# A change to a kernel

A Trainium2 kernel in raw Bass. Each change is traced through the code before it is run; then its result is given, and at the end why.

## The inputs

From the reference program:

~~~python
kernel_name = 'mk_adj_preln_d4_adj_r2_1f9b5d'
~~~

The reference program's inputs, by name, type and shape:

~~~text
x: float32 [16, 512, 256]
adj: float32 [16, 512, 512]
nodemask: bool [16, 512]
L0_gnn_W1: float32 [512, 256]
L0_gnn_b1: float32 [512]
L0_gnn_gamma: float32 [512]
L0_gnn_beta: float32 [512]
L0_gnn_W2: float32 [256, 512]
L0_gnn_b2: float32 [256]
L1_gnn_W_qkv: float32 [256, 1536]
L1_gnn_W_out: float32 [512, 256]
L1_gnn_b_out: float32 [256]
L2_gnn_w: float32 [256, 256]
L2_gnn_a: float32 [256]
L3_gnn_W: float32 [256, 512]
~~~

## The kernel

This version passes the check below. Parts that the changes do not touch are left out, as marked.

~~~python
from contextlib import ExitStack
import concourse.bass as bass
from concourse import mybir
F32 = mybir.dt.float32
F16 = mybir.dt.float16
U8 = mybir.dt.uint8
ALU = mybir.AluOpType
ACT = mybir.ActivationFunctionType
AX_X = mybir.AxisListType.X
P = 128
BATCHES = 16
NODES = 512
NT = NODES // P
D = 256
FD = D // P
DH = 512
HD = DH // P
HEADS = 8
DIM_HEAD = 64
PAIRS = HEADS // 2
EPS_LN = 1e-5
EPS_DEG = 1e-6
MIX = 0.33
TANH_RANGE = 8.0
LEAK = 0.1
MASKED = 1e30
TINY = 1.2e-38
BANKS = 3
def front_tasks():
    t4 = range(NT)
    tasks = [("load_adj",), ("mask",), ("hmat",), ("ln0",)]
    tasks += [("ht", t) for t in t4]
    tasks += [("dn",), ("h0",)]
    tasks += [("gexp", t) for t in t4]
    tasks += [("m", t) for t in t4]
    tasks += [("u", f) for f in range(FD)]
    tasks += [("w1", t) for t in t4]
    tasks += [("ln1",), ("pad",), ("ln1_apply",)]
    tasks += [("gt", h) for h in range(HD)]
    tasks += [("z", t) for t in t4]
    tasks += [("m2", t) for t in t4]
    tasks += [("x1", t) for t in t4]
    tasks += [("ln2",), ("pad",), ("h1",)]
    tasks += [("h1t", f) for f in range(FD)]
    for p in range(PAIRS):
        tasks += [("qk", p, 0), ("qk", p, 1), ("stack", p)]
    return [("F",) + t for t in tasks]
def back_tasks():
    t4 = range(NT)
    tasks = [("deg",)]
    tasks += [("at", t) for t in t4]
    tasks += [("lnb2",), ("pad",), ("h2",), ("sb",)]
    tasks += [("h2t", f) for f in range(FD)]
    tasks += [("y", t) for t in t4]
    tasks += [("pair_exp", t) for t in t4]
    tasks += [("pad",), ("pad",)]
    tasks += [("o2", t) for t in t4]
    tasks += [("lnb3",), ("pad",), ("h3",)]
    tasks += [("h3t", f) for f in range(FD)]
    tasks += [("zp", t) for t in t4]
    tasks += [("agg", t) for t in t4]
    tasks += [("store",)]
    return [("B",) + t for t in tasks]
def attention_ticks():
    tiles = HEADS * NT
    ticks = []
    for g in range(tiles + 3):
        tick = []
        if g < tiles:
            tick.append(("A", "score", g))
        if 1 <= g <= tiles:
            tick.append(("A", "norm", g - 1))
        if 2 <= g <= tiles + 1:
            tick.append(("A", "turn", g - 2))
        if g >= 3 and (g - 3) % NT == NT - 1:
            tick.append(("A", "pv", (g - 3) // NT))
        ticks.append(tick)
    return ticks
def spread(a, b):
    out, i, j = [], 0, 0
    while i < len(a) or j < len(b):
        if j >= len(b) or (i < len(a) and i * len(b) <= j * len(a)):
            out.append(a[i])
            i += 1
        else:
            out.append(b[j])
            j += 1
    return out
def body_order(with_front, with_back):
    head = [("A", "v", t) for t in range(NT)]
    if with_back:
        head += [("B", "load_adj")] + [("B", "wo", t) for t in range(NT)]
    if with_front:
        head += [("F", "load_x")]
    rest = spread(front_tasks() if with_front else [], back_tasks() if with_back else [])
    ticks = attention_ticks()
    order, done = list(head), 0
    for n, tick in enumerate(ticks):
        order += tick
        upto = len(rest) * (n + 1) // len(ticks)
        order += rest[done:upto]
        done = upto
    return order
BANK_USES = {"ht", "dn", "m", "u", "w1", "gt", "z", "m2", "x1", "h1t", "qk", "v",
             "wo", "at", "sb", "h2t", "y", "o2", "h3t", "zp", "agg"}
class Batch:
    def __init__(self, turn, offset):
        self.turn, self.offset = turn, offset
    def exists(self):
        return not isinstance(self.turn, int) or 2 * self.turn + self.offset >= 0
    def before(self, n=1):
        return Batch(self.turn, self.offset - n)
    @property
    def index(self):
        return self.turn * 2 + self.offset
    @property
    def slot(self):
        return self.offset % 2
    def nth(self, per, k):
        return self.turn * (2 * per) + (self.offset * per + k)
def parts(fori):
    yield {"F": Batch(0, 0)}, [("F", "load_x")] + front_tasks()
    yield {"F": Batch(0, 1), "A": Batch(0, 0)}, body_order(True, False)
    with fori(0, (BATCHES - 2) // 2) as turn:
        for k in (1, 2):
            yield ({"F": Batch(turn, k + 1), "A": Batch(turn, k), "B": Batch(turn, k - 1)},
                   body_order(True, True))
    yield {"A": Batch(0, BATCHES - 1), "B": Batch(0, BATCHES - 2)}, body_order(False, True)
    yield {"B": Batch(0, BATCHES - 1)}, ([("B", "load_adj")] + [("B", "wo", t) for t in range(NT)]
                                         + back_tasks())
def walk(fori, handlers, start_part=None):
    for batches, order in parts(fori):
        if start_part:
            start_part(batches, order)
        for n, (stage, name, *where) in enumerate(order):
            if name != "pad" and (stage, name) in handlers:
                handlers[stage, name](batches[stage], *where)
def gnn_kernel(nc, x, adj, nodemask, W1, b1, gamma, beta, W2, b2, Wqkv, Wout, bout, w, a, W3, out):
    with ExitStack() as ctx:
        def sb(name, shape, dt=F32):
            return ctx.enter_context(nc.sbuf_tensor(name, shape, dt))
        def sem(name):
            return ctx.enter_context(nc.semaphore(name))
        ident = sb("ident", [P, P])
        ident16 = sb("ident16", [P, P], F16)
        ones = sb("ones", [P, P])
        half_power = sb("half_power", [P, NT])
        eps_tile = sb("eps_tile", [P, NT])
        minus_one = sb("minus_one", [P, NT])
        w1t = sb("w1t", [P, FD, DH])
        w2t = sb("w2t", [P, HD, D])
        wqk = sb("wqk", [P, 2, FD, DH])
        wv = sb("wv", [P, FD, DH])
        wo = sb("wo", [P, PAIRS, D])
        wl2 = sb("wl2", [P, FD, D])
        w3t = sb("w3t", [P, FD, 2 * D])
        b1row = sb("b1row", [P, DH])
        b2row = sb("b2row", [P, D])
        boutrow = sb("boutrow", [P, D])
        warow = sb("warow", [P, D])
        gcol = sb("gcol", [P, HD])
        bcol = sb("bcol", [P, HD])
        wacol = sb("wacol", [P, FD])
        adjf = sb("adjf", [P, 2, NT, NODES])
        hmat = sb("hmat", [P, NT, NODES], F16)
        htm = sb("htm", [P, NT, NODES], F16)
        SPLIT = 2 * D + 2
        hz = sb("hz", [P, NT, SPLIT], F16)
        mm = sb("mm", [P, NT, 2, D], F16)
        colf = sb("colf", [P, FD, NODES])
        rbuf = sb("rbuf", [P, NT, DH])
        xs = sb("xs", [P, 2, NT, D])
# ... lines 173 to 183 left out
        binv = sb("binv", [P, NT])
# ... lines 185 to 213 left out
        bank = [ctx.enter_context(nc.psum_tensor(f"bank{i}", [P, 512], F32)) for i in range(BANKS)]
        psS = [ctx.enter_context(nc.psum_tensor(f"psS{i}", [P, 512], F32)) for i in range(2)]
        psT = [ctx.enter_context(nc.psum_tensor(f"psT{i}", [P, 512], F32)) for i in range(2)]
        psO = ctx.enter_context(nc.psum_tensor("psO", [P, 512], F32))
# ... lines 218 to 230 left out
        ready = {n: sem(f"{n}_ready") for n in sorted(BANK_USES | {"score", "turn", "pv"})}
        by_act = {n: sem(f"{n}_act") for n in ("ht", "m", "u", "gt", "z", "m2", "h1t", "qk", "v",
                                              "turn", "pv", "at", "sb", "h2t", "y", "h3t", "zp")}
        by_dve = {n: sem(f"{n}_dve") for n in ("dn", "m", "w1", "z", "m2", "x1", "qk", "v", "score",
                                              "turn", "pv", "wo", "o2", "agg")}
# ... lines 236 to 248 left out
        LNS = ("ln0", "ln1", "ln2", "lnb2", "lnb3")
# ... lines 250 to 275 left out
        def use_number(name, where):
            if name == "qk":
                return 2 * where[0] + where[1] + 1
            if name == "sb":
                return 4
            return (where[0] if where else 0) + 1
        sp_went = sem("sp_went")
        dve_went = sem("dve_went")
        current = {}
        def bank_uses(order):
            return [task for task in order if task[1] in BANK_USES]
        def note_part(batches, order):
            current["uses"] = bank_uses(order)
        def bank_of(b, name, *where):
            n = next(i for i, task in enumerate(current["uses"]) if task[1:] == (name,) + where)
            return bank[n % BANKS][:]
        block = ctx.enter_context(nc.Block())
        @block.sync
        def _(sp):
# ... lines 295 to 312 left out
            def load_adj(b):
# ... lines 314 to 320 left out
                elif b.before(1).exists():
# ... lines 322 to 324 left out
                    sp.sem_inc(sp_went, 1)
                sp.dma_start(adjf[:, b.slot], adj[b.index].rearrange("(t p) c -> p t c", p=P)).then_inc(adj_in, 16)
                sp.dma_start(wcol[:], adj[b.index, 0, :].rearrange("(t p) -> p t", p=P),
                             allow_slow_non_contiguous=True).then_inc(adj_in, 16)
                sp.dma_start(mcol8[:], nodemask[b.index].rearrange("(t p) -> p t", p=P),
                             allow_slow_non_contiguous=True).then_inc(mask_in, 16)
                sp.dma_start(mrow8[:], nodemask[b.index].partition_broadcast(P)).then_inc(mask_in, 16)
            def load_x(b):
                if b.before(2).exists():
                    sp.wait_ge(by_dve["wo"], b.before(2).nth(4, 4))
                    sp.sem_inc(sp_went, 1)
                sp.dma_start(xs[:, b.slot], x[b.index].rearrange("(t p) d -> p t d", p=P)).then_inc(x_in, 16)
            def stack(b, p):
                sp.wait_ge(by_act["qk"], b.nth(8, 2 * p + 2))
                sp.sem_inc(sp_went, 1)
                sp.wait_ge(by_dve["qk"], b.nth(8, 2 * p + 2))
                sp.sem_inc(sp_went, 1)
                if b.before().exists():
                    sp.wait_ge(ready["score"], b.before().nth(32, 8 * p + 8))
                    sp.sem_inc(sp_went, 1)
                for e in range(2):
# ... lines 346 to 351 left out
            def load_adjb(b):
                if b.before().exists():
                    sp.wait_ge(ready["agg"], b.before().nth(4, 4))
                    sp.sem_inc(sp_went, 1)
                sp.dma_start(adjb[:], adj[b.index].rearrange("(t p) c -> p t c", p=P)).then_inc(adjb_in, 16)
            def store(b):
                sp.wait_ge(by_dve["agg"], b.nth(4, 4))
                sp.sem_inc(sp_went, 1)
                sp.wait_ge(sum_done, b.nth(4, 4))
                sp.sem_inc(sp_went, 1)
                sp.dma_start(out[b.index].rearrange("(t p) d -> p t d", p=P), hb[:]).then_inc(out_stored, 16)
# ... lines 363 to 366 left out
        def _(pool):
# ... lines 368 to 378 left out
            def ln_scales(name, chain):
                def scales(b):
# ... lines 381 to 387 left out
                    pool.tensor_tensor(vpe[:, chain], moments[:, chain, :, 0], rstd[:, chain],
                                       ALU.mult).then_inc(ln_scale[name], 1)
                    pool.wait_ge(ln_scale[name], b.nth(4, 3))
                    pool.tensor_tensor(nmr[:, chain], vpe[:, chain], minus_one[:],
                                       ALU.mult).then_inc(ln_scale[name], 1)
                return scales
            def h0(b):
                pool.wait_ge(h0_done, b.nth(4, 4))
                pool.tensor_tensor(xs[:, b.slot], xs[:, b.slot], hrow[:], ALU.add).then_inc(xh_done, 1)
                pool.wait_ge(h0_high, b.nth(1, 1))
                pool.tensor_tensor(hz[:, :, D + 2:], hrow[:], hz[:, :, 0:D], ALU.subtract).then_inc(h0_low, 1)
                pool.wait_ge(xh_done, b.nth(2, 1))
                pool.tensor_tensor(xs[:, b.slot], xs[:, b.slot],
                                   b2row[:].unsqueeze(1).to_broadcast([P, NT, D]), ALU.add).then_inc(xh_done, 1)
            def gexp(b, t):
                tile = adjf[:, b.slot, t, :]
                pool.wait_ge(gexp_done, b.nth(4, t + 1))
                pool.wait_ge(hmat_done, b.nth(1, 1))
                pool.tensor_tensor(tile, tile, colf[:, t % 2, :], ALU.add).then_inc(gadd_done, 1)
                pool.wait_ge(gadd_done, b.nth(8, 2 * t + 1))
                pool.wait_ge(mask_done, b.nth(4, 4))
                pool.tensor_tensor(tile, tile, mrow[:], ALU.mult).then_inc(gadd_done, 1)
                pool.wait_ge(gadd_done, b.nth(8, 2 * t + 2))
                pool.tensor_tensor(tile, tile, mcol[:, t:t + 1].to_broadcast([P, NODES]),
                                   ALU.mult).then_inc(shared_done, 1)
            def h1(b):
                pool.wait_ge(h1_done, b.nth(4, 4))
                pool.tensor_tensor(xs[:, b.slot], xs[:, b.slot],
                                   boutrow[:].unsqueeze(1).to_broadcast([P, NT, D]), ALU.add).then_inc(xbias_done, 1)
            def pair_exp(b, t):
                pool.wait_ge(pexp_done, b.nth(4, t + 1))
                pool.wait_ge(by_act["at"], b.nth(4, t + 1))
                pool.tensor_tensor(th[:, t, :], th[:, t, :], adjb[:, t, :], ALU.mult).then_inc(pair_done, 1)
            walk(pool.Fori, {("F", "ln0"): ln_scales("ln0", 0), ("F", "h0"): h0, ("F", "gexp"): gexp,
                             ("F", "ln1"): ln_scales("ln1", 0), ("F", "ln2"): ln_scales("ln2", 0),
# ... lines 423 to 425 left out
        def _(act):
# ... lines 427 to 433 left out
            def ht(b, t):
                act.wait_ge(ready["ht"], b.nth(4, t + 1))
                act.activation(htm[:, t, :], bank_of(b, "ht", t).bitcast(F16)[:, 0:NODES], ACT.Copy)\
                    .then_inc(by_act["ht"], 1)
            def h0(b):
                act.wait_ge(ln_scale["ln0"], b.nth(4, 4))
                act.wait_ge(x_in, b.nth(16, 16))
                for t in range(NT):
                    act.activation(hrow[:, t, :], xs[:, b.slot, t, :], ACT.Relu, bias=nmr[:, 0, t:t + 1],
                                   scale=rstd[:, 0, t:t + 1]).then_inc(h0_done, 1)
            def gexp(b, t):
                act.wait_ge(adj_in, b.nth(32, 32))
                if t == 0 and b.before().exists():
                    act.wait_ge(ready["v"], b.before().nth(4, 4))
                if t >= 2:
                    act.wait_ge(gadd_done, b.nth(8, 2 * (t - 2) + 1))
                act.activation(colf[:, t % 2, :], adjf[:, b.slot, t, :], ACT.Exp, scale=-1.0).then_inc(gexp_done, 1)
            def m(b, t):
                act.wait_ge(binv_done, b.nth(8, 2 * t + 2))
                act.activation(mm[:, t, 0, :], bank_of(b, "m", t)[:, 0:D], ACT.Copy,
                               scale=binv[:, t:t + 1]).then_inc(by_act["m"], 1)
            def u(b, f):
                act.wait_ge(ready["u"], b.nth(2, f + 1))
                act.wait_ge(gadd_done, b.nth(8, 7))
                act.activation(colf[:, f, :], bank_of(b, "u", f), ACT.Copy).then_inc(by_act["u"], 1)
            def w1(b, t):
                act.wait_ge(by_dve["w1"], b.nth(4, t + 1))
                act.activation(rbuf[:, t, :], rbuf[:, t, :], ACT.Relu).then_inc(relu_done, 1)
            def ln1_apply(b):
                act.wait_ge(ln_scale["ln1"], b.nth(4, 4))
                for t in range(NT):
                    act.activation(rbuf[:, t, :], rbuf[:, t, :], ACT.Identity, bias=nmr[:, 0, t:t + 1],
                                   scale=rstd[:, 0, t:t + 1]).then_inc(g1_done, 1)
            def gt(b, h):
                act.wait_ge(ready["gt"], b.nth(4, h + 1))
                act.activation(rbuf[:, :, h * P:(h + 1) * P],
                               bank_of(b, "gt", h).rearrange("p (t n) -> p t n", t=NT), ACT.Identity,
                               bias=bcol[:, h:h + 1], scale=gcol[:, h:h + 1]).then_inc(by_act["gt"], 1)
            def z(b, t):
                act.wait_ge(ready["z"], b.nth(4, t + 1))
                act.activation(hz[:, t, 0:D], bank_of(b, "z", t)[:, 0:D], ACT.Copy).then_inc(by_act["z"], 1)
            def m2(b, t):
                act.wait_ge(ready["m2"], b.nth(4, t + 1))
                act.activation(mm[:, t, 0, :], bank_of(b, "m2", t)[:, 0:D], ACT.Copy,
                               scale=binv[:, t:t + 1]).then_inc(by_act["m2"], 1)
            def h1(b):
                act.wait_ge(ln_scale["ln2"], b.nth(4, 4))
                for t in range(NT):
                    act.activation(hrow[:, t, :], xs[:, b.slot, t, :], ACT.Relu, bias=nmr[:, 0, t:t + 1],
                                   scale=rstd[:, 0, t:t + 1]).then_inc(h1_done, 1)
            def h1t(b, f):
                act.wait_ge(ready["h1t"], b.nth(2, f + 1))
                act.activation(colf[:, f, :], bank_of(b, "h1t", f), ACT.Copy).then_inc(by_act["h1t"], 1)
            def qk(b, p, c):
                act.wait_ge(ready["qk"], b.nth(8, 2 * p + c + 1))
                if p >= 2:
                    act.wait_ge(stack_in[p - 2], b.nth(128, 128))
                elif b.before().exists():
                    act.wait_ge(stack_in[p + 2], b.before().nth(128, 128))
                act.activation(nat[:, p % 2, 2 * c, :], bank_of(b, "qk", p, c), ACT.Copy).then_inc(by_act["qk"], 1)
            def v(b, t):
                act.wait_ge(ready["v"], b.nth(4, t + 1))
                act.activation(vs[:, t, :, 0, :], bank_of(b, "v", t).rearrange("p (h d) -> p h d", h=HEADS),
                               ACT.Copy).then_inc(by_act["v"], 1)
            def score(b, g):
                act.wait_ge(nbias_done, b.nth(32, g + 1))
                if g >= NT:
                    act.wait_ge(attn_done, b.nth(32, g - NT + 1))
                elif b.before().exists():
                    act.wait_ge(attn_done, b.before().nth(32, 32 - NT + g + 1))
                act.activation(sm[:, g % NT, :], sm[:, g % NT, :], ACT.Exp, bias=nbias[:, g % NT:g % NT + 1],
                               scale=escale[:, b.slot, g % NT:g % NT + 1],
                               accum_out=esum[:, g % NT:g % NT + 1]).then_inc(exp_done, 1)
            def turn(b, g):
                act.wait_ge(ready["turn"], b.nth(32, g + 1))
                h, t = g // NT, g % NT
                if h >= 2:
                    act.wait_ge(ready["pv"], b.nth(8, h - 1))
                act.activation(pt[:, h % 2, 0, :, t * P:(t + 1) * P],
                               psT[g % 2][:].rearrange("p (j n) -> p j n", j=NT), ACT.Copy).then_inc(by_act["turn"], 1)
            def pv(b, h):
                act.wait_ge(ready["pv"], b.nth(8, h + 1))
                if h >= 1:
                    act.wait_ge(by_dve["pv"], b.nth(8, h))
                elif b.before().exists():
                    act.wait_ge(by_dve["pv"], b.before().nth(8, 8))
                act.activation(otmp[:], psO[DIM_HEAD:P, :], ACT.Copy).then_inc(by_act["pv"], 1)
            def at(b, t):
                act.wait_ge(ready["at"], b.nth(4, t + 1))
                act.wait_ge(deg_step, b.nth(3, 1))
                act.activation(adjb[:, t, :], bank_of(b, "at", t), ACT.Copy).then_inc(by_act["at"], 1)
            def h2(b):
                act.wait_ge(ln_scale["lnb2"], b.nth(4, 4))
                if b.before().exists():
                    act.wait_ge(out_stored, b.before().nth(16, 16))
                for t in range(NT):
                    act.activation(hb[:, t, :], xb[:, t, :], ACT.Relu, bias=nmr[:, 1, t:t + 1],
                                   scale=rstd[:, 1, t:t + 1]).then_inc(h2_done, 1)
            def sb_(b):
                act.wait_ge(ready["sb"], b.nth(1, 1))
                for j in range(NT):
                    act.activation(th[:, :, j * P:(j + 1) * P],
                                   bank_of(b, "sb").rearrange("p (t n) -> p t n", t=NT), ACT.Tanh,
                                   bias=sj8[:, j:j + 1], scale=1.0 / TANH_RANGE).then_inc(by_act["sb"], 1)
            def h2t(b, f):
                act.wait_ge(ready["h2t"], b.nth(2, f + 1))
                act.activation(hbt[:, f, :], bank_of(b, "h2t", f), ACT.Copy).then_inc(by_act["h2t"], 1)
            def y(b, t):
                act.wait_ge(ready["y"], b.nth(4, t + 1))
                if b.before().exists():
                    act.wait_ge(by_dve["agg"], b.before().nth(4, 4))
                act.activation(yz[:, t, 0:D], bank_of(b, "y", t)[:, 0:D], ACT.Copy).then_inc(by_act["y"], 1)
            def pair_exp(b, t):
                act.wait_ge(leaky_done, b.nth(4, t + 1))
                act.activation(th[:, t, :], th[:, t, :], ACT.Exp, scale=TANH_RANGE).then_inc(pexp_done, 1)
            def h3(b):
                act.wait_ge(ln_scale["lnb3"], b.nth(4, 4))
                act.wait_ge(sj_done, b.nth(5, 4))
                for t in range(NT):
                    act.activation(hb[:, t, :], xb[:, t, :], ACT.Relu, bias=nmr[:, 1, t:t + 1],
                                   scale=rstd[:, 1, t:t + 1]).then_inc(h3_done, 1)
            def h3t(b, f):
                act.wait_ge(ready["h3t"], b.nth(2, f + 1))
                act.activation(hbt[:, f, :], bank_of(b, "h3t", f), ACT.Copy).then_inc(by_act["h3t"], 1)
            def zp(b, t):
                act.wait_ge(ready["zp"], b.nth(4, t + 1))
                act.activation(yz[:, t, 0:D], bank_of(b, "zp", t)[:, 0:D], ACT.Copy).then_inc(by_act["zp"], 1)
                act.activation(hb[:, t, :], bank_of(b, "zp", t)[:, D:], ACT.Copy).then_inc(by_act["zp"], 1)
            walk(act.Fori, {
                ("F", "ht"): ht, ("F", "h0"): h0, ("F", "gexp"): gexp, ("F", "m"): m, ("F", "u"): u,
# ... lines 564 to 569 left out
        def _(dve):
# ... lines 571 to 576 left out
            for f in range(FD):
                dve.tensor_scalar(hb[:, f, 0:P], ident[:], wacol[:, f:f + 1], None, ALU.mult).then_inc(s_wa, 1)
            dve.wait_ge(s_wturn, FD + HD + 2 * FD + 1)
            dve.tensor_copy(warow[:], bank[2][:, 0:D]).then_inc(s_wready, 1)
            def mask(b):
                dve.wait_ge(mask_in, b.nth(32, 32))
                if b.before(2).exists():
                    dve.wait_ge(exp_done, b.before(2).nth(32, 32))
                dve.tensor_copy(mrow[:], mrow8[:]).then_inc(mask_done, 1)
                dve.tensor_copy(mcol[:], mcol8[:]).then_inc(mask_done, 1)
                dve.wait_ge(mask_done, b.nth(4, 2))
                dve.tensor_scalar(mbias[:, b.slot], mrow[:], 1.0, MASKED, ALU.subtract, ALU.mult).then_inc(mask_done, 1)
                dve.tensor_scalar(escale[:, b.slot], mcol[:], DIM_HEAD ** -0.5, None, ALU.mult).then_inc(mask_done, 1)
            def hmat_(b):
                dve.wait_ge(adj_in, b.nth(32, 32))
                dve.tensor_scalar(hmat[:], adjf[:, b.slot], 0.0, None, ALU.not_equal).then_inc(hmat_done, 1)
                dve.tensor_copy(wcol2[:, :, 0], wcol[:]).then_inc(wcol_done, 1)
                dve.wait_ge(wcol_done, b.nth(2, 1))
                dve.tensor_tensor(wcol2[:, :, 1], wcol[:], wcol2[:, :, 0], ALU.subtract).then_inc(wcol_done, 1)
            def norm(name, chain, source, arrived):
                def moments_of(b):
                    arrived(b)
                    for t in range(NT):
                        dve.bn_stats(stats[:, chain, t, :], source(b)[:, t, :]).then_inc(ln_stats[name], 1)
                    for t in range(NT):
                        dve.wait_ge(ln_stats[name], b.nth(4, t + 1))
                        dve.sem_inc(dve_went, 1)
                        dve.bn_aggr(moments[:, chain, t, :], stats[:, chain, t, :]).then_inc(ln_moments[name], 1)
                return moments_of
            def dn(b):
                dve.wait_ge(ready["dn"], b.nth(1, 1))
                dve.reduce_sum(dsum[:], bank_of(b, "dn")[:, 0:2 * NT].rearrange("p (t c) -> p t c", c=2), AX_X)\
                    .then_inc(by_dve["dn"], 1)
                dve.wait_ge(by_dve["dn"], b.nth(1, 1))
                dve.tensor_scalar(dpos[:], dsum[:], 0.0, None, ALU.is_gt).then_inc(dn_step, 1)
                dve.tensor_scalar(dinv[:], dsum[:], TINY, None, ALU.max).then_inc(dn_step, 1)
                dve.wait_ge(dn_step, b.nth(4, 2))
                dve.reciprocal(dinv[:], dinv[:]).then_inc(dn_step, 1)
                dve.wait_ge(dn_step, b.nth(4, 3))
                dve.tensor_tensor(dinv[:], dinv[:], dpos[:], ALU.mult).then_inc(dn_step, 1)
            def h0(b):
                dve.wait_ge(h0_done, b.nth(4, 4))
                dve.tensor_copy(hz[:, :, 0:D], hrow[:]).then_inc(h0_high, 1)
            def m(b, t):
                dve.wait_ge(ready["m"], b.nth(4, t + 1))
                dve.tensor_scalar(binv[:, t:t + 1], bank_of(b, "m", t)[:, D:D + 1], 1.0, None, ALU.max)\
                    .then_inc(binv_done, 1)
                dve.wait_ge(binv_done, b.nth(8, 2 * t + 1))
                dve.reciprocal(binv[:, t:t + 1], binv[:, t:t + 1]).then_inc(binv_done, 1)
                dve.wait_ge(by_act["m"], b.nth(4, t + 1))
                dve.scalar_tensor_tensor(mm[:, t, 1, :], bank_of(b, "m", t)[:, 0:D], binv[:, t:t + 1],
                                         mm[:, t, 0, :], ALU.mult, ALU.subtract).then_inc(by_dve["m"], 1)
            def w1(b, t):
                dve.wait_ge(ready["w1"], b.nth(4, t + 1))
                dve.wait_ge(dn_step, b.nth(4, 4))
                dve.scalar_tensor_tensor(rbuf[:, t, :], bank_of(b, "w1", t), dinv[:, t:t + 1], b1row[:],
                                         ALU.mult, ALU.add).then_inc(by_dve["w1"], 1)
            def z(b, t):
                dve.wait_ge(by_act["z"], b.nth(4, t + 1))
                dve.tensor_tensor(hz[:, t, D + 2:], bank_of(b, "z", t)[:, 0:D], hz[:, t, 0:D], ALU.subtract)\
                    .then_inc(by_dve["z"], 1)
            def m2(b, t):
                dve.wait_ge(by_act["m2"], b.nth(4, t + 1))
                dve.scalar_tensor_tensor(mm[:, t, 1, :], bank_of(b, "m2", t)[:, 0:D], binv[:, t:t + 1],
                                         mm[:, t, 0, :], ALU.mult, ALU.subtract).then_inc(by_dve["m2"], 1)
            def x1(b, t):
                dve.wait_ge(ready["x1"], b.nth(4, t + 1))
                dve.wait_ge(xh_done, b.nth(2, 2))
                dve.scalar_tensor_tensor(xs[:, b.slot, t, :], bank_of(b, "x1", t)[:, 0:D], dinv[:, t:t + 1],
                                         xs[:, b.slot, t, :], ALU.mult, ALU.add).then_inc(by_dve["x1"], 1)
            def qk(b, p, c):
                dve.wait_ge(by_act["qk"], b.nth(8, 2 * p + c + 1))
                dve.tensor_tensor(nat[:, p % 2, 2 * c + 1, :], bank_of(b, "qk", p, c), nat[:, p % 2, 2 * c, :],
                                  ALU.subtract).then_inc(by_dve["qk"], 1)
            def v(b, t):
                dve.wait_ge(by_act["v"], b.nth(4, t + 1))
                dve.tensor_tensor(vs[:, t, :, 1, :], bank_of(b, "v", t).rearrange("p (h d) -> p h d", h=HEADS),
                                  vs[:, t, :, 0, :], ALU.subtract).then_inc(by_dve["v"], 1)
            def score(b, g):
                s = slice(g % NT, g % NT + 1)
                dve.wait_ge(ready["score"], b.nth(32, g + 1))
                if g >= NT:
                    dve.wait_ge(ready["turn"], b.nth(32, g - NT + 1))
                elif b.before().exists():
                    dve.wait_ge(ready["turn"], b.before().nth(32, 32 - NT + g + 1))
                dve.sem_inc(dve_went, 1)
                dve.tensor_tensor_reduce(sm[:, g % NT, :], psS[g % 2][:], mbias[:, b.slot], 1.0, -3.4e38,
                                         ALU.add, ALU.max, smax[:, s]).then_inc(by_dve["score"], 1)
                dve.wait_ge(by_dve["score"], b.nth(32, g + 1))
                dve.scalar_tensor_tensor(nbias[:, s], smax[:, s], -1.0, escale[:, b.slot, s], ALU.mult,
                                         ALU.mult).then_inc(nbias_done, 1)
            def norm_(b, g):
                s = slice(g % NT, g % NT + 1)
                dve.wait_ge(exp_done, b.nth(32, g + 1))
                dve.reciprocal(einv[:, s], esum[:, s]).then_inc(einv_done, 1)
                dve.wait_ge(einv_done, b.nth(32, g + 1))
                if g < NT:
                    dve.wait_ge(shared_done, b.nth(4, g + 1))
                dve.scalar_tensor_tensor(sm[:, g % NT, :], sm[:, g % NT, :], einv[:, s],
                                         adjf[:, b.slot, g % NT, :], ALU.mult, ALU.add).then_inc(attn_done, 1)
            def turn(b, g):
                h, t = g // NT, g % NT
                dve.wait_ge(by_act["turn"], b.nth(32, g + 1))
                cols = slice(t * P, (t + 1) * P)
                dve.tensor_tensor(pt[:, h % 2, 1, :, cols], psT[g % 2][:].rearrange("p (j n) -> p j n", j=NT),
                                  pt[:, h % 2, 0, :, cols], ALU.subtract).then_inc(by_dve["turn"], 1)
            def pv(b, h):
                dve.wait_ge(by_act["pv"], b.nth(8, h + 1))
                if h == 0 and b.before().exists():
                    dve.wait_ge(ready["wo"], b.before().nth(4, 4))
                rows = slice((h % 2) * DIM_HEAD, (h % 2 + 1) * DIM_HEAD)
                dve.tensor_tensor(ot[rows, h // 2, :], psO[0:DIM_HEAD, :], otmp[:], ALU.add).then_inc(by_dve["pv"], 1)
            def wo_(b, t):
                dve.wait_ge(ready["wo"], b.nth(4, t + 1))
                dve.wait_ge(xbias_done, b.nth(1, 1))
                dve.scalar_tensor_tensor(xb[:, t, :], bank_of(b, "wo", t)[:, 0:D], MIX, xs[:, b.slot, t, :],
                                         ALU.mult, ALU.add).then_inc(by_dve["wo"], 1)
            def deg_(b):
                dve.wait_ge(adjb_in, b.nth(16, 16))
                dve.reduce_sum(deg[:], adjb[:], AX_X).then_inc(deg_step, 1)
                dve.wait_ge(deg_step, b.nth(3, 1))
                dve.tensor_scalar(rdeg[:], deg[:], EPS_DEG, None, ALU.max).then_inc(deg_step, 1)
                dve.wait_ge(deg_step, b.nth(3, 2))
                dve.reciprocal(rdeg[:], rdeg[:]).then_inc(deg_step, 1)
            def h2(b):
                for t in range(NT):
                    dve.wait_ge(h2_done, b.nth(4, t + 1))
                    if t == 0 and b.before().exists():
                        dve.wait_ge(ready["o2"], b.before().nth(4, 4))
                    dve.tensor_tensor_reduce(th[:, 1 + t // 2, t % 2 * D:(t % 2 + 1) * D], hb[:, t, :], warow[:], 1.0, 0.0, ALU.mult, ALU.add,
                                             sj[:, t:t + 1]).then_inc(sj_done, 1)
                dve.wait_ge(sj_done, b.nth(5, 4))
                dve.tensor_scalar(sj8[:], sj[:], 1.0 / TANH_RANGE, None, ALU.mult).then_inc(sj_done, 1)
                for t in range(NT):
                    dve.tensor_scalar(th[:, 0, t * P:(t + 1) * P], ident[:], sj[:, t:t + 1], None, ALU.mult)\
                        .then_inc(diag_done, 1)
            def pair_exp(b, t):
                dve.wait_ge(by_act["sb"], b.nth(4, 4))
                dve.scalar_tensor_tensor(th[:, t, :], th[:, t, :], LEAK, th[:, t, :], ALU.mult, ALU.max)\
                    .then_inc(leaky_done, 1)
            def o2(b, t):
                s = slice(t, t + 1)
                dve.wait_ge(ready["o2"], b.nth(4, t + 1))
                dve.reciprocal(rden[:, s], bank_of(b, "o2", t)[:, D:D + 1]).then_inc(rden_done, 1)
                dve.wait_ge(rden_done, b.nth(8, 2 * t + 1))
                dve.tensor_tensor(rden[:, s], rden[:, s], deg[:, s], ALU.mult).then_inc(rden_done, 1)
                dve.wait_ge(rden_done, b.nth(8, 2 * t + 2))
                dve.scalar_tensor_tensor(xb[:, t, :], bank_of(b, "o2", t)[:, 0:D], rden[:, s], xb[:, t, :],
                                         ALU.mult, ALU.add).then_inc(by_dve["o2"], 1)
            def agg(b, t):
                dve.wait_ge(ready["agg"], b.nth(4, t + 1))
                dve.scalar_tensor_tensor(hb[:, t, :], bank_of(b, "agg", t)[:, 0:D], rdeg[:, t:t + 1],
                                         hb[:, t, :], ALU.mult, ALU.add).then_inc(by_dve["agg"], 1)
                dve.wait_ge(by_dve["agg"], b.nth(4, t + 1))
                dve.scalar_tensor_tensor(hb[:, t, :], hb[:, t, :], 0.0, xb[:, t, :], ALU.max, ALU.add)\
                    .then_inc(sum_done, 1)
            def x_here(b):
                dve.wait_ge(x_in, b.nth(16, 16))
            def relu_here(b):
                dve.wait_ge(relu_done, b.nth(4, 4))
            def x1_here(b):
                dve.wait_ge(by_dve["x1"], b.nth(4, 4))
            def x2_here(b):
                dve.wait_ge(by_dve["wo"], b.nth(4, 4))
            def x3_here(b):
                dve.wait_ge(by_dve["o2"], b.nth(4, 4))
            walk(dve.Fori, {
                ("F", "mask"): mask, ("F", "hmat"): hmat_, ("F", "dn"): dn, ("F", "h0"): h0, ("F", "m"): m,
                ("F", "ln0"): norm("ln0", 0, lambda b: xs[:, b.slot], x_here),
                ("F", "ln1"): norm("ln1", 0, lambda b: rbuf[:], relu_here),
                ("F", "ln2"): norm("ln2", 0, lambda b: xs[:, b.slot], x1_here),
                ("F", "w1"): w1, ("F", "z"): z, ("F", "m2"): m2, ("F", "x1"): x1, ("F", "qk"): qk,
                ("A", "v"): v, ("A", "score"): score, ("A", "norm"): norm_, ("A", "turn"): turn, ("A", "pv"): pv,
                ("B", "wo"): wo_, ("B", "deg"): deg_, ("B", "h2"): h2, ("B", "pair_exp"): pair_exp,
                ("B", "lnb2"): norm("lnb2", 1, lambda b: xb[:], x2_here),
                ("B", "lnb3"): norm("lnb3", 1, lambda b: xb[:], x3_here),
                ("B", "o2"): o2, ("B", "agg"): agg}, note_part)
        @block.tensor
        def _(pe):
            pe.wait_ge(s_wload, 16 * 17)
            pe.wait_ge(s_const, 7)
            sources = ([[rbuf[:, h, f * P:(f + 1) * P] for h in range(HD)] for f in range(FD)]
                       + [[th[:, o, h * P:(h + 1) * P] for o in range(FD)] for h in range(HD)]
                       + [[th[:, FD + o, (1 - half) * D + f * P:(1 - half) * D + (f + 1) * P] for o in range(FD)]
                          for f in range(FD) for half in range(2)])
            for n, blocks in enumerate(sources):
                if n >= 2:
                    pe.wait_ge(s_wcopy, n - 1)
                for i, src in enumerate(blocks):
                    last = pe.transpose(bank[n % 2][:, i * P:(i + 1) * P], src, ident[:])
                last.then_inc(s_wturn, 1)
            pe.wait_ge(s_wa, 2 * FD)
            for f in range(FD):
                last = pe.matmul(bank[2][:, f * P:(f + 1) * P], ones[:], hb[:, f, 0:P], start=True, stop=True)
            last.then_inc(s_wturn, 1)
            pe.wait_ge(s_wready, 1)
            pe.wait_ge(s_wcopy, len(sources))
            state = {}
            def start_part(batches, order):
                note_part(batches, order)
                state["batches"], state["uses"] = batches, bank_uses(order)
                if "A" in batches:
                    pe.wait_ge(by_dve["qk"], batches["A"].nth(8, 8))
                if "B" in batches and batches["B"].before().exists():
                    pe.wait_ge(by_dve["agg"], batches["B"].before().nth(4, 4))
                if "B" in batches and "A" not in batches:
                    pe.wait_ge(by_dve["v"], batches["B"].nth(4, 4))
            def claim(b, stage, name, *where):
                n = state["uses"].index((stage, name) + where)
                if n >= BANKS:
                    s, before, *at_ = state["uses"][n - BANKS]
                    sems, per = freed[before]
                    if before == "zp":
                        per, k = 8, 2 * at_[0] + 2
                    else:
                        k = use_number(before, at_)
                    pe.wait_ge(sems[before], state["batches"][s].nth(per, k))
                return bank[n % BANKS][:]
            def ht(b, t):
                pe.wait_ge(hmat_done, b.nth(1, 1))
                out_ = claim(b, "F", "ht", t).bitcast(F16)
                for i in range(NT):
                    last = pe.transpose(out_[:, i * P:(i + 1) * P], hmat[:, i, t * P:(t + 1) * P], ident16[:])
                last.then_inc(ready["ht"], 1)
            def dn(b):
                pe.wait_ge(by_act["ht"], b.nth(4, 4))
                pe.wait_ge(wcol_done, b.nth(2, 2))
                out_ = claim(b, "F", "dn")
                for i in range(NT):
                    for e in range(NT):
                        last = pe.matmul(out_[:, 2 * i:2 * i + 2], htm[:, e, i * P:(i + 1) * P], wcol2[:, e, :],
                                         start=(e == 0), stop=(e == NT - 1))
                last.then_inc(ready["dn"], 1)
            def m(b, t):
                pe.wait_ge(h0_low, b.nth(1, 1))
                out_ = claim(b, "F", "m", t)
                for i in range(NT):
                    lhs = hmat[:, i, t * P:(t + 1) * P]
                    pe.matmul(out_[:, 0:D + 2], lhs, hz[:, i, 0:D + 2], start=(i == 0), stop=False)
                    last = pe.matmul(out_[:, 0:D], lhs, hz[:, i, D + 2:], start=False, stop=(i == NT - 1))
                last.then_inc(ready["m"], 1)
            def u(b, f):
                pe.wait_ge(by_dve["m"], b.nth(4, 4))
                out_ = claim(b, "F", "u", f)
                for e in range(NT):
                    for part in range(2):
                        last = pe.matmul(out_, mm[:, e, part, f * P:(f + 1) * P], htm[:, e, :],
                                         start=(e == 0 and part == 0), stop=(e == NT - 1 and part == 1))
                last.then_inc(ready["u"], 1)
            def w1(b, t):
                pe.wait_ge(by_act["u"], b.nth(2, 2))
                out_ = claim(b, "F", "w1", t)
                for f in range(FD):
                    last = pe.matmul(out_, colf[:, f, t * P:(t + 1) * P], w1t[:, f, :],
                                     start=(f == 0), stop=(f == FD - 1))
                last.then_inc(ready["w1"], 1)
            def gt(b, h):
                pe.wait_ge(g1_done, b.nth(4, 4))
                out_ = claim(b, "F", "gt", h)
                for t in range(NT):
                    last = pe.transpose(out_[:, t * P:(t + 1) * P], rbuf[:, t, h * P:(h + 1) * P], ident[:])
                last.then_inc(ready["gt"], 1)
            def z(b, t):
                pe.wait_ge(by_act["gt"], b.nth(4, 4))
                out_ = claim(b, "F", "z", t)
                for h in range(HD):
                    last = pe.matmul(out_[:, 0:D], rbuf[:, t, h * P:(h + 1) * P], w2t[:, h, :],
                                     start=(h == 0), stop=(h == HD - 1))
                last.then_inc(ready["z"], 1)
            def m2(b, t):
                pe.wait_ge(by_dve["z"], b.nth(4, 4))
                out_ = claim(b, "F", "m2", t)
                for i in range(NT):
                    lhs = hmat[:, i, t * P:(t + 1) * P]
                    pe.matmul(out_[:, 0:D], lhs, hz[:, i, 0:D], start=(i == 0), stop=False)
                    last = pe.matmul(out_[:, 0:D], lhs, hz[:, i, D + 2:], start=False, stop=(i == NT - 1))
                last.then_inc(ready["m2"], 1)
            def x1(b, t):
                pe.wait_ge(by_dve["m2"], b.nth(4, 4))
                out_ = claim(b, "F", "x1", t)
                for e in range(NT):
                    for part in range(2):
                        last = pe.matmul(out_[:, 0:D], htm[:, e, t * P:(t + 1) * P], mm[:, e, part, :],
                                         start=(e == 0 and part == 0), stop=(e == NT - 1 and part == 1))
                last.then_inc(ready["x1"], 1)
            def turned_rows(name, stage, done, source):
                def rows(b, f):
                    pe.wait_ge(done, b.nth(4, 4))
                    out_ = claim(b, stage, name, f)
                    for t in range(NT):
                        last = pe.transpose(out_[:, t * P:(t + 1) * P], source[:, t, f * P:(f + 1) * P], ident[:])
                    last.then_inc(ready[name], 1)
                return rows
            def qk(b, p, c):
                pe.wait_ge(by_act["h1t"], b.nth(2, 2))
                out_ = claim(b, "F", "qk", p, c)
                for f in range(FD):
                    last = pe.matmul(out_, wqk[:, c, f, p * P:(p + 1) * P], colf[:, f, :],
                                     start=(f == 0), stop=(f == FD - 1))
                last.then_inc(ready["qk"], 1)
            def v(b, t):
                pe.wait_ge(by_act["h1t"], b.nth(2, 2))
                out_ = claim(b, "A", "v", t)
                for f in range(FD):
                    last = pe.matmul(out_, colf[:, f, t * P:(t + 1) * P], wv[:, f, :],
                                     start=(f == 0), stop=(f == FD - 1))
                last.then_inc(ready["v"], 1)
            def score(b, g):
                h, t = g // NT, g % NT
                pe.wait_ge(stack_in[h // 2], b.nth(128, 128))
                if g >= 2:
                    pe.wait_ge(by_dve["score"], b.nth(32, g - 1))
                elif b.before().exists():
                    pe.wait_ge(by_dve["score"], b.before().nth(32, 31 + g))
                for part in range(2):
                    last = pe.matmul(psS[g % 2][:], qs[:, h, t * P:(t + 1) * P], ks[:, h, part, :],
                                     start=(part == 0), stop=(part == 1))
                last.then_inc(ready["score"], 1)
            def turn(b, g):
                pe.wait_ge(attn_done, b.nth(32, g + 1))
                if g >= 2:
                    pe.wait_ge(by_dve["turn"], b.nth(32, g - 1))
                elif b.before().exists():
                    pe.wait_ge(by_dve["turn"], b.before().nth(32, 31 + g))
                for j in range(NT):
                    last = pe.transpose(psT[g % 2][:, j * P:(j + 1) * P], sm[:, g % NT, j * P:(j + 1) * P], ident[:])
                last.then_inc(ready["turn"], 1)
            def pv(b, h):
                pe.wait_ge(by_dve["turn"], b.nth(32, NT * (h + 1)))
                if h == 0:
                    pe.wait_ge(by_dve["v"], b.nth(4, 4))
                if h >= 1:
                    pe.wait_ge(by_dve["pv"], b.nth(8, h))
                elif b.before().exists():
                    pe.wait_ge(by_dve["pv"], b.before().nth(8, 8))
                for j in range(NT):
                    for part in range(2):
                        last = pe.matmul(psO[:], vs[:, j, h].rearrange("p c d -> p (c d)"), pt[:, h % 2, part, j, :],
                                         start=(j == 0 and part == 0), stop=(j == NT - 1 and part == 1))
                last.then_inc(ready["pv"], 1)
            def wo_(b, t):
                pe.wait_ge(by_dve["pv"], b.nth(8, 8))
                out_ = claim(b, "B", "wo", t)
                for p in range(PAIRS):
                    last = pe.matmul(out_[:, 0:D], ot[:, p, t * P:(t + 1) * P], wo[:, p, :],
                                     start=(p == 0), stop=(p == PAIRS - 1))
                last.then_inc(ready["wo"], 1)
            def at(b, t):
                pe.wait_ge(adjb_in, b.nth(16, 16))
                out_ = claim(b, "B", "at", t)
                for j in range(NT):
                    last = pe.transpose(out_[:, j * P:(j + 1) * P], adjb[:, t, j * P:(j + 1) * P], ident[:])
                last.then_inc(ready["at"], 1)
            def sb_(b):
                pe.wait_ge(diag_done, b.nth(4, 4))
                out_ = claim(b, "B", "sb")
                pe.matmul(out_, ones[:], th[:, 0, :], start=True, stop=True).then_inc(ready["sb"], 1)
            def y(b, t):
                pe.wait_ge(by_act["h2t"], b.nth(2, 2))
                out_ = claim(b, "B", "y", t)
                for f in range(FD):
                    last = pe.matmul(out_[:, 0:D], hbt[:, f, t * P:(t + 1) * P], wl2[:, f, :],
                                     start=(f == 0), stop=(f == FD - 1))
                last.then_inc(ready["y"], 1)
            def o2(b, t):
                pe.wait_ge(pair_done, b.nth(4, t + 1))
                pe.wait_ge(by_act["y"], b.nth(4, 4))
                out_ = claim(b, "B", "o2", t)
                for j in range(NT):
                    last = pe.matmul(out_[:, 0:D + 1], th[:, t, j * P:(j + 1) * P], yz[:, j, 0:D + 1],
                                     start=(j == 0), stop=(j == NT - 1))
                last.then_inc(ready["o2"], 1)
            def zp(b, t):
                pe.wait_ge(by_act["h3t"], b.nth(2, 2))
                out_ = claim(b, "B", "zp", t)
                for f in range(FD):
                    last = pe.matmul(out_, hbt[:, f, t * P:(t + 1) * P], w3t[:, f, :],
                                     start=(f == 0), stop=(f == FD - 1))
                last.then_inc(ready["zp"], 1)
            def agg(b, t):
                pe.wait_ge(by_act["zp"], b.nth(8, 8))
                out_ = claim(b, "B", "agg", t)
                for j in range(NT):
                    last = pe.matmul(out_[:, 0:D], adjb[:, t, j * P:(j + 1) * P], yz[:, j, 0:D],
                                     start=(j == 0), stop=(j == NT - 1))
                last.then_inc(ready["agg"], 1)
# ... lines 963 to 969 left out
_INS = ["x", "adj", "nodemask", "L0_gnn_W1", "L0_gnn_b1", "L0_gnn_gamma", "L0_gnn_beta", "L0_gnn_W2",
        "L0_gnn_b2", "L1_gnn_W_qkv", "L1_gnn_W_out", "L1_gnn_b_out", "L2_gnn_w", "L2_gnn_a", "L3_gnn_W"]
_OUTS = [((BATCHES, NODES, D), "float32")]
def kernel(**inputs):
# ... lines 974 to 979 left out
    for name in _INS:
# ... lines 981 to 984 left out
        args.append(nc.dram_tensor(f"in_{name}_dram", a.shape, _mybir.dt.from_np(a.dtype), kind="ExternalInput").ap())
    for i, (shape, dtype) in enumerate(_OUTS):
        dt = _mybir.dt.from_np(_np.dtype(dtype))
        args.append(nc.dram_tensor(f"out_{i}_dram", shape, dt, kind="ExternalOutput").ap())
# ... lines 989 to 993 left out
~~~

## The check

Each version is built for the chip and then run in the instruction-level simulator with its race detector on. The run must end, and the outputs must be finite and agree with the reference within bounds. A version can fail by a data race, a semaphore race, a deadlock, NaN or inf, wrong values, a read of memory that it has not written, or a refusal by the build. The simulator fills memory that was never written with NaN and refuses most reads of bytes that still belong to an earlier tile.

## Change 1, to the kernel above

~~~diff
--- before.py
+++ after.py
@@ -26,6 +26,21 @@
 MASKED = 1e30
 TINY = 1.2e-38
 BANKS = 3
+def with_lows(order):
+    out, waiting = [], []
+    for task in order:
+        if waiting and task[0] == waiting[0][0] and task[1] in BANK_USES and task[1] + "_low" != waiting[0][1]:
+            out += waiting
+            waiting = []
+        out.append(task)
+        if task[1] in BANK_USES:
+            out += waiting
+            waiting = []
+            if task[1] in SPLIT_PRODUCTS:
+                waiting = [(task[0], task[1] + "_low") + task[2:]]
+                if task[1] == "qk" and task[3] == 1:
+                    waiting.append(("F", "stack", task[2]))
+    return out + waiting
 def front_tasks():
     t4 = range(NT)
     tasks = [("load_adj",), ("mask",), ("hmat",), ("ln0",)]
@@ -42,8 +57,7 @@
     tasks += [("x1", t) for t in t4]
     tasks += [("ln2",), ("pad",), ("h1",)]
     tasks += [("h1t", f) for f in range(FD)]
-    for p in range(PAIRS):
-        tasks += [("qk", p, 0), ("qk", p, 1), ("stack", p)]
+    tasks += [("qk", p, c) for p in range(PAIRS) for c in range(2)]
     return [("F",) + t for t in tasks]
 def back_tasks():
     t4 = range(NT)
@@ -70,10 +84,15 @@
             tick.append(("A", "score", g))
         if 1 <= g <= tiles:
             tick.append(("A", "norm", g - 1))
+        tick.append(None)
         if 2 <= g <= tiles + 1:
             tick.append(("A", "turn", g - 2))
+        tick.append(None)
+        if 2 <= g <= tiles + 1:
+            tick.append(("A", "turn_low", g - 2))
         if g >= 3 and (g - 3) % NT == NT - 1:
             tick.append(("A", "pv", (g - 3) // NT))
+        tick.append(None)
         ticks.append(tick)
     return ticks
 def spread(a, b):
@@ -94,15 +113,21 @@
         head += [("F", "load_x")]
     rest = spread(front_tasks() if with_front else [], back_tasks() if with_back else [])
     ticks = attention_ticks()
-    order, done = list(head), 0
-    for n, tick in enumerate(ticks):
-        order += tick
-        upto = len(rest) * (n + 1) // len(ticks)
-        order += rest[done:upto]
-        done = upto
-    return order
+    order, done, seen = list(head), 0, 0
+    places = sum(task is None for tick in ticks for task in tick)
+    for tick in ticks:
+        for task in tick:
+            if task:
+                order.append(task)
+                continue
+            seen += 1
+            upto = len(rest) * seen // places
+            order += rest[done:upto]
+            done = upto
+    return with_lows(order)
 BANK_USES = {"ht", "dn", "m", "u", "w1", "gt", "z", "m2", "x1", "h1t", "qk", "v",
              "wo", "at", "sb", "h2t", "y", "o2", "h3t", "zp", "agg"}
+SPLIT_PRODUCTS = {"m", "z", "m2", "qk", "v"}
 class Batch:
     def __init__(self, turn, offset):
         self.turn, self.offset = turn, offset
@@ -119,7 +144,7 @@
     def nth(self, per, k):
         return self.turn * (2 * per) + (self.offset * per + k)
 def parts(fori):
-    yield {"F": Batch(0, 0)}, [("F", "load_x")] + front_tasks()
+    yield {"F": Batch(0, 0)}, with_lows([("F", "load_x")] + front_tasks())
     yield {"F": Batch(0, 1), "A": Batch(0, 0)}, body_order(True, False)
     with fori(0, (BATCHES - 2) // 2) as turn:
         for k in (1, 2):
@@ -617,15 +642,16 @@
             def h0(b):
                 dve.wait_ge(h0_done, b.nth(4, 4))
                 dve.tensor_copy(hz[:, :, 0:D], hrow[:]).then_inc(h0_high, 1)
+            def m_low(b, t):
+                dve.wait_ge(by_act["m"], b.nth(4, t + 1))
+                dve.scalar_tensor_tensor(mm[:, t, 1, :], bank_of(b, "m", t)[:, 0:D], binv[:, t:t + 1],
+                                         mm[:, t, 0, :], ALU.mult, ALU.subtract).then_inc(by_dve["m"], 1)
             def m(b, t):
                 dve.wait_ge(ready["m"], b.nth(4, t + 1))
                 dve.tensor_scalar(binv[:, t:t + 1], bank_of(b, "m", t)[:, D:D + 1], 1.0, None, ALU.max)\
                     .then_inc(binv_done, 1)
                 dve.wait_ge(binv_done, b.nth(8, 2 * t + 1))
                 dve.reciprocal(binv[:, t:t + 1], binv[:, t:t + 1]).then_inc(binv_done, 1)
-                dve.wait_ge(by_act["m"], b.nth(4, t + 1))
-                dve.scalar_tensor_tensor(mm[:, t, 1, :], bank_of(b, "m", t)[:, 0:D], binv[:, t:t + 1],
-                                         mm[:, t, 0, :], ALU.mult, ALU.subtract).then_inc(by_dve["m"], 1)
             def w1(b, t):
                 dve.wait_ge(ready["w1"], b.nth(4, t + 1))
                 dve.wait_ge(dn_step, b.nth(4, 4))
@@ -742,11 +768,11 @@
                 dve.wait_ge(by_dve["o2"], b.nth(4, 4))
             walk(dve.Fori, {
                 ("F", "mask"): mask, ("F", "hmat"): hmat_, ("F", "dn"): dn, ("F", "h0"): h0, ("F", "m"): m,
-                ("F", "ln0"): norm("ln0", 0, lambda b: xs[:, b.slot], x_here),
+                ("F", "m_low"): m_low, ("F", "ln0"): norm("ln0", 0, lambda b: xs[:, b.slot], x_here),
                 ("F", "ln1"): norm("ln1", 0, lambda b: rbuf[:], relu_here),
                 ("F", "ln2"): norm("ln2", 0, lambda b: xs[:, b.slot], x1_here),
-                ("F", "w1"): w1, ("F", "z"): z, ("F", "m2"): m2, ("F", "x1"): x1, ("F", "qk"): qk,
-                ("A", "v"): v, ("A", "score"): score, ("A", "norm"): norm_, ("A", "turn"): turn, ("A", "pv"): pv,
+                ("F", "w1"): w1, ("F", "z_low"): z, ("F", "m2_low"): m2, ("F", "x1"): x1, ("F", "qk_low"): qk,
+                ("A", "v_low"): v, ("A", "score"): score, ("A", "norm"): norm_, ("A", "turn_low"): turn, ("A", "pv"): pv,
                 ("B", "wo"): wo_, ("B", "deg"): deg_, ("B", "h2"): h2, ("B", "pair_exp"): pair_exp,
                 ("B", "lnb2"): norm("lnb2", 1, lambda b: xb[:], x2_here),
                 ("B", "lnb3"): norm("lnb3", 1, lambda b: xb[:], x3_here),
~~~

### Trace

1. Hunks in order.
 - `with_lows`: new order pass. It emits `X_low` tasks for X in `SPLIT_PRODUCTS`, and `("F","stack",p)` after `qk_low` p,1.
 - `front_tasks`: `stack` leaves the list; the eight `qk` tasks stay.
 - `attention_ticks`: three `None` places per tick; `turn_low` added before `pv`.
 - `body_order`: spreads `rest` over the places and returns `with_lows(order)`.
 - `SPLIT_PRODUCTS` = m, z, m2, qk, v.
 - `parts`: the first part is wrapped; the last part is not.
 - DVE `m` is split into `m` and `m_low`; the DVE table maps `z_low`, `m2_low`, `qk_low`, `v_low`, `turn_low` to the old bodies.
 Semaphores touched by position: `by_dve` of m, z, m2, qk, v, turn; `stack_in`; banks 0 to 2, `psT`, `pt`, `vs`, `hz`, `mm`, `nat`.

2. Names at definition time. `with_lows` reads `BANK_USES` and `SPLIT_PRODUCTS` as globals when called, and the calls come from `parts` during the build, so both exist. `task[3] == 1` is read only for `qk`, whose tuple is ("F","qk",p,c), so index 3 is c. Tasks such as ("A","score",g) have string names, so `task[1] + "_low"` is legal.

3. Does `with_lows` emit each low once? In the branch before the append, the condition is: waiting nonempty, same stage, a bank use, and `task[1] + "_low" != waiting[0][1]`. For the run m0, m1, m2, m3, u0: m0 is appended, waiting = [m_low 0]. m1 has the same name, so it is appended, then m_low 0 is emitted and waiting = [m_low 1]. At u0, waiting m_low 3 is emitted before u0. With a bank use of B between, say m0, y0, m1: y0 differs in stage, so it is appended first and then m_low 0 follows. Every low is emitted once, and `return out + waiting` covers the tail.

4. Is a low delayed beyond the claim of its bank? `bank_of` finds the use by `task[1:] == (name,)+where`; `m_low` calls `bank_of(b,"m",t)`, whose name is a bank use, so the index resolves. Lows are not in `BANK_USES`, so n is unchanged by them. On PE, `claim` of use n waits for the freeing semaphore of use n-3. A low of use k is emitted right after use k+1 on DVE, or before it. Use k+3 is the first that needs it, so PE is not blocked by a DVE task after use k+3. DVE handlers of use k+1 (such as `m(1)`) wait for `ready` of k+1 only, whose claim needs use k-2. That closes in order.

5. Does PE use k+1 itself need the low of use k, when DVE executes k+1 first? Within a stage and a new name, the low is emitted before (z3 then m2 0: PE `m2` waits `by_dve["z"]` 4; low z3 precedes). Across stages, use k+1 might be a B use depending on an F low, or A use: head order is v0..v3, wo0. wo is stage B, so v_low 3 is emitted after wo0. PE `wo_(0)` waits `by_dve["pv"]` of its own batch B, nth(8,8): the previous part's pv. DVE `wo_` waits `ready["wo"]` and `xbias_done`, neither depending on v_low 3. In the part without a B, after v3 comes load_x, then attention and F tasks.

6. Question: v_low 3 without a B part (part 2, F=1, A=0). Waiting = [("A","v_low",3)] until the next bank use. `rest` then starts with load_adj, mask, hmat, ln0, ht. The first `ht` is stage F, and v_low 3 follows it. What needs `by_dve["v"]`? PE `pv(0)` waits nth(4,4), at tick 6. Ticks 0..34 have 105 places. Front tasks: 4+4+2+4+4+2+4+3+4+4+4+4+3+2+8 = 56. Place index s gives upto = 56s//105; ht0 is task 5, at s = 10, that is tick 3. v_low 3 therefore lands in tick 3, before pv at tick 6. On DVE no wait in ticks 0 to 3 depends on it: `norm_` for g<4 waits `shared_done` of batch A, done in part 1.

7. PE `ht` in the same part: claim n = 4 waits use 1 (v1), whose low came after v2. Fine. PE `ht` waits `hmat_done`; DVE `hmat_` waits `adj_in`, and `load_adj`'s guards are partly left out. Its data dependences: adjf slot of b is last used by A of b-2, finished in the preceding part. Closed on the printed lines.

8. Last part, body_order(False, True), A=15, B=14: head has v0..3, load_adj, wo0..3. Fine as step 5. `start_part` waits: `by_dve["qk"]` nth(8,8) of A before anything on PE. DVE's qk_low(3,1) of the previous part is flushed by `out + waiting` at part end, after all of DVE's attention tasks or before, provided the PE start-of-part wait is satisfiable: DVE reaches it without needing the next part. Yes, because everything in the part is emitted before the next part.

9. Last part alone: "B" and not "A": PE waits `by_dve["v"]` of B nth(4,4); v_low 3 was emitted in the previous part. Closed.

10. Semaphore counts. `by_dve["m"]`, 4 per batch, incremented by m_low t in order t; PE `u` waits nth(4,4). Claim of u0 (n) waits for the freeing of an m use; `freed` is in lines left out. For m, DVE's low follows ACT's copy through `by_act["m"]`.

11. ACT/DVE ordering in m: ACT `m` waits `binv_done` nth(8, 2t+2), incremented by DVE `m`. Reordering: DVE does m(t+1)'s tensor_scalar before m_low(t). m(t+1) reads bank (n+1)%3 column 256, while ACT reads bank n%3: different banks. ACT of t+1 waits `binv_done` for t+1. PSUM: DVE m_low(t) on bank n may overlap ACT? It waits `by_act["m"]` t+1. ACT is on bank n+1 then. No bank is shared.

12. Does m_low see `binv[:, t]`? The reciprocal by DVE precedes; `by_act["m"]` is only incremented after ACT waited `binv_done` 2t+2, which orders the read transitively.

13. turn_low. Places between `turn` and `turn_low` hold rest tasks. DVE turn body waits `by_act["turn"]` g+1; ACT's `turn` is at the old place. PE `turn(g)` waits `by_dve["turn"]` g-1, that is turn_low(g-2), emitted two ticks before in DVE order. DVE `score(g)` at tick g waits `ready["turn"]` g-3, meaning PE turn(g-4): done. pv(h) is at g = 4h+6; PE pv needs turn_low through 4h+3, emitted one tick before on DVE. Good.

14. pt hazard: turn_low of tile g writes `pt[:, h%2, 1]`; h ≥ 2 needs pv(h-2) read. ACT waits `ready["pv"]` h-1, and DVE waits on ACT. Closed. Can that pv deadlock? pv(0) is at tick 6; ACT turn(8) is at tick 10.

15. qk and `stack`. ACT `qk(p,c)` for p≥2 waits `stack_in[p-2]`=128 for the batch. SP `stack(p)` waits by_act and by_dve qk 2p+2. Now stack follows qk_low(p,1), after use k+1. The next F qk is (p+1,0); stack p then is after qk(p+1,0) at the latest. stack(p) is needed by ACT qk(p+2,0), so the order is safe. ACT's wait covers both c, but also DVE's write to `nat[:, p%2, 2c+1]` is gated through `by_act["qk"]`. Fine.

16. SP `stack` also waits `ready["score"]` of the earlier batch nth(32, 8p+8). In F=k+1, A=k, stack(p) overwrites qs/ks heads 2p, 2p+1 while A scores them, up to 8p+8; stack 3 needs score 31, at tick 31. Question: does ACT qk(2,0) waiting on stack 0 block an earlier score? stack 0 needs 8 scores and qk comes very late: with 56 front tasks, qk starts at index 48. Task 48 is placed at s = 91 (56·91//105 = 48) to 92, that is tick 30; with front and back spread the fractions are similar. qk(2,0) is index 52, at s = 100, tick 33. stack 3 waits score 32, issued at tick 31 on PE, without depending on qk(3,1). Then qk(p≤1) on ACT waits `stack_in[p+2]` of the earlier batch: done by SP. DVE's qk_low(0,0) waits by_act qk, whose PE/ACT forerunners sit earlier in order.

17. Does SP order block? SP's tasks: load_adj, load_x, stack, load_adjb, store. `load_adj` for B is in the head, and `store` is the last back task, waiting `by_dve["agg"]`, `sum_done`. If stack(3) is after store or before, each waits only on tasks earlier in the common order. stack(3), emitted with qk_low(3,1), may come after a B use such as agg; its position is common to all queues. No reverse edge.

18. A low held over non-bank tasks: z_low 3 before m2 0, then m2_low 3 before x1 0 flush by the same-stage rule. ln2 and ACT h1 come after x1. qk_low(3,1) is last in F. Between m(3) and u0 no nonbank F task lies, and v_low over `score` is step 6. In the first part, qk(3,1) ends with `out + waiting`, giving qk_low, stack 3.

19. Cross-stage mixing within `waiting`: m_low waiting, then a v use? v is only in the head. Waiting holds one F entry (or qk_low plus stack), since every bank use flushes it. At the head: waiting v_low 3, then wo0 flushes. No A bank use exists later. Sound.

20. hz hazard. ACT z(t) writes `hz[:, t, 0:D]` after g1 and gt; z_low(t) writes the low half. PE m reads of hz ended before `ready["m"]` 4, and z follows through u, w1. Next batch's h0 copies hz after m2 read it; DVE dn/h0 of the next part are behind PE m2 through x1. Deferral by one use cannot cross these.

21. colf: v reads `colf`; ACT gexp t=0 waits `ready["v"]` of the earlier batch. Unchanged by v_low. `vs`: ACT v(t) of the next batch writes vs after PE pv(7); PE v of the next part is queued behind pv(7), and matmuls complete in program order, as the Trainium skill states in its TensorE page. v_low waits on ACT's v, so it inherits this.

22. DVE neighbours of m_low: m(t+1)'s reciprocal writes binv column t+1, while m_low reads column t. No overlap. `rbuf`, `xs` handlers are unmoved relative to their waits. Bank conflict on bank n between DVE low k and PE use k+3 closes by `claim`, which waits `by_dve` for z, m2, qk, v, m as the split products' last reader; the `freed` table itself is left out.

23. Back tasks against moved places: `deg` reads adjb; B's wo is in the head, and `at` has ready. Finer distribution only changes the interleave; intra-stage order is preserved. `moments`/`rstd` chain 0 and 1 are separate. `th` in h2 waits `ready["o2"]`. Shared `wcol`: next `load_adj` guards are left out.

24. gexp/norm coupling: norm_ of A waits `shared_done` of its own batch, finished a part earlier. F mask waits `exp_done` of before(2): complete. F gexp writes adjf slot b; A uses the other slot. Interleave is free there.

25. Weighing. The riskiest new access is the deferred DVE read of a bank in `m_low`/`v_low`. It closes by the flush after the next use in `with_lows` against `claim`'s distance of three, and by `by_act` waits. The moved `stack` is needed only by `qk(p+2,0)`, two pairs later. No fault was found; the forecast is a pass, with the left-out `freed` and `load_adj` lines as residual risk.

Verdict before the run: it passes the check (chance of passing: 85 in 100).

### Result

The version passed the check.

## Why change 1 passed

A near version deadlocked:

~~~text
DeadlockException: Deadlock detected!
simulate(): machine quiescent with 27 timeline(s) still parked — deadlock:
  core 0 I-1026: parked on SemWait { wait: SyncWait { sync_type: semaphore, id: 196, ant_name: Some("ln2_scale"), wait_mode: sem_ge_imm, wait_value: Some(4), wait_reg: None }, receive_overhead_ns: 8 }
  core 0 I-2919: parked on SemWait { wait: SyncWait { sync_type: semaphore, id: 136, ant_name: Some("x1_ready"), wait_mode: sem_ge_imm, wait_value: Some(1), wait_reg: None }, receive_overhead_ns: 11 }
[cut]
~~~

From that version to this one:

~~~diff
--- before.py
+++ after.py
@@ -30,4 +30,7 @@
     out, waiting = [], []
     for task in order:
+        if waiting and task[0] == waiting[0][0] and task[1] in BANK_USES and task[1] + "_low" != waiting[0][1]:
+            out += waiting
+            waiting = []
         out.append(task)
         if task[1] in BANK_USES:
~~~

The easiest place to break is the end of a split run whose next bank use has its own DVE handler: m2 followed by x1. PE `x1` waits `pe.wait_ge(by_dve["m2"], b.nth(4, 4))`, so its first tile needs the fourth `m2_low`. DVE `x1` waits `ready["x1"]`. If DVE meets x1 0 before m2_low 3, each side waits for the other.

The added test in `with_lows`, `task[1] + "_low" != waiting[0][1]`, flushes the pending low before a use of the same stage with another name, so m2_low 3 stands ahead of x1 0.

The near version lacks that test: it appends x1 0 and only then emits the low. Its message shows `x1_ready` parked at 1, most likely DVE's first x1, and `ln2_scale` at 4, likely ACT `h1` further down the chain. The m to u and z to m2 boundaries survive there because DVE has no handler under `u` or `m2`.

The rule comes from the code: on an in-order queue, a task must not wait on a result that needs a later task of that queue. The skill's PSUM page states the strict FIFO for VectorE.

On a chip. No chip run of this version is shown, and a pass in the simulator leaves that open.

The trace in hindsight. The forecast was right. Step 18 decided it ("m2_low 3 before x1 0 flush by the same-stage rule"), after steps 3 and 5 ran that rule.

Step 4 is false: "Use k+3 is the first that needs it". Use k+1 can need it: in the first part x1 0 directly follows m2 3, and PE `x1` waits four `by_dve["m2"]`. Also "wait for `ready` of k+1 only": DVE `x1` also waits `xh_done`, and `wo_`, whose first use follows v3, also waits `xbias_done`.

Step 16 is false in "Task 48 is placed at s = 91": index 48 needs `upto` 49, first reached at s = 92; tick 30 stands.

Step 8 calls A=15, B=14 the last part; a part with B=15 alone follows it, as step 9 has it.

Step 25 ranks the deferred bank read above the x1 cycle. It is also false in "needed only by `qk(p+2,0)`": PE `score` waits `stack_in[h // 2]` of its batch, and for p of 2 and 3 ACT `qk(p-2, c)` of the next batch waits `stack_in[p]`. Both waits come in the next part, after every `stack` of this one, so the order still holds. Steps 10 and 22 lean on the left-out `freed`, steps 7 and 23 on `load_adj` guards. The pass settles these doubts for the simulator only.

To carry over. When a change defers half of a task in a shared in-order list, check at the end of each run whether the next task on that same engine waits on a product that needs the deferred half.
